# A change to a kernel

A Trainium2 kernel in raw Bass. Each change is traced through the code before it is run; then its result is given, and at the end why.

## The inputs

From the reference program:

~~~python
kernel_name = 'mk_gps_d2_gnn_r64_6ef481'
~~~

The reference program's inputs, by name, type and shape:

~~~text
x: float32 [128, 512]
src: int32 [2048]
dst: int32 [2048]
edge_weight: float32 [2048]
L0_gnn_W_gcn: float32 [2, 512, 512]
L0_gnn_b_gcn: float32 [2, 512]
L0_gnn_W_mlp: float32 [2, 512, 512]
L0_gnn_b_mlp: float32 [2, 512]
L0_mix_Wq: float32 [512, 512]
L0_mix_Wkv: float32 [1024, 512]
L0_ffn_Wg: float32 [512, 8]
L0_ffn_W1: float32 [8, 512, 1024]
L0_ffn_b1: float32 [8, 1024]
L0_ffn_W2: float32 [8, 1024, 512]
L0_ffn_b2: float32 [8, 512]
L1_gnn_W: float32 [512, 512]
L1_gnn_b: float32 [512]
L1_gnn_diffusion_weights: float32 [4]
L1_mix_W_qkv: float32 [512, 1536]
L1_mix_W_out: float32 [512, 512]
L1_mix_b_out: float32 [512]
L1_ffn_gate_w: float32 [512, 16]
L1_ffn_routing_bias: float32 [16]
L1_ffn_w1: float32 [16, 512, 1365]
L1_ffn_w2: float32 [16, 512, 1365]
L1_ffn_w3: float32 [16, 1365, 512]
L1_ffn_sw1: float32 [512, 1365]
L1_ffn_sw2: float32 [512, 1365]
L1_ffn_sw3: float32 [1365, 512]
~~~

## The kernel

This version passes the check below. Parts that the changes do not touch are left out, as marked.

~~~python
import numpy as np
import concourse.bass as bass
from concourse import mybir
ALU = mybir.AluOpType
ACT = mybir.ActivationFunctionType
AX_X = mybir.AxisListType.X
F32 = mybir.dt.float32
F32R = mybir.dt.float32r
I32 = mybir.dt.int32
P = 128
D = 512
KT = D // P
EDGES = 2048
ET = EDGES // P
EQ = 4
HEADS = 8
DH = D // HEADS
PAIRS = HEADS // 2
PW = 2 * (DH + 1)
# ... lines 20 to 22 left out
EG = P // TOP0
GROUPS = E0 // EG
CHUNKS0 = F0 // D
# ... lines 26 to 35 stand in the diff
TINY = 1e-37
def even(n):
    return n + n % 2
def up32(n):
    return -(-n // 32) * 32
def gps_kernel(nc, x, src, dst, edge_weight, gcn_w, gcn_b, mlp_w, mlp_b, wq, wkv, wg0, w1_0, b1_0, w2_0, b2_0,
               gnn_w, gnn_b, diffusion, wqkv, wout, bout, gate_w, gate_b, w1, w2, w3, sw1, sw2, sw3, out):
# ... lines 43 to 51 stand in the diff
    def place(name, shape, dt, at):
        return nc.alloc_sbuf_tensor_at(name, shape, dt, offset=at)
    class Cursor:
        def __init__(self, at):
            self.at = at
        def __call__(self, name, shape, dt=F32):
# ... lines 58 to 66 stand in the diff
    c = Cursor(at_b)
    wq_raw = c("wq_raw", [P, KT, D])
    wkv_raw = c("wkv_raw", [P, 2 * KT, D])
    gcn_w_sb, mlp_w_sb = [], []
# ... lines 71 to 80 stand in the diff
    mlp_b_row = c("mlp_b_row", [1, 2, D])
    c = Cursor(at_c)
    wk_sb = c("wk_sb", [P, KT, D])
    wv_sb = c("wv_sb", [P, KT, D])
    gnn_w_sb = c("gnn_w_sb", [P, KT, D])
    l1_rows = Cursor(c.at)
# ... lines 87 to 103 stand in the diff
    x2 = d("x2", [P, D])
    x3 = x0
    xn = d("xn", [P, D])
    xnT = d("xnT", [P, KT, P])
    xT_hi = d("xT_hi", [P, KT, P], F32R)
    xT_lo = d("xT_lo", [P, KT, P], F32R)
    ident = d("ident", [P, P])
    iota = d("iota", [P, P])
    ones = d("ones", [P, P])
# ... lines 113 to 121 left out
    gate1_w = d("gate1_w", [P, KT, E1])
    gate1_b = d("gate1_b", [1, E1])
# ... lines 124 to 137 left out
    rank0 = d("rank0", [P, EG])
    small = d("small", [P, 8])
    logits1 = d("logits1", [P, E1])
    rank1 = d("rank1", [P, E1])
    weights1 = d("weights1", [P, 1 + E1])
# ... lines 143 to 152 stand in the diff
    v_aug = e("v_aug", [P, HEADS, DH + 1])
    kv_diag = e("kv_diag", [P, PAIRS, PW])
# ... lines 155 to 171 left out
    exT = f("exT", [P, KT, P])
    mid = f("mid", [P, D])
    midT = f("midT", [P, KT, P])
    unit_out = f("unit_out", [P, D])
    assert max(d.at, e.at, f.at) <= nc.sbuf_usable_end, (d.at, e.at)
    ps = nc.alloc_psum_tensor("ps", [P, 8, 512], F32)
    def bank(i):
# ... lines 179 to 184 stand in the diff
        return nc.alloc_semaphore(name)
    ld_x, ld_edges, ld_small, ld_rows = sem("ld_x"), sem("ld_edges"), sem("ld_small"), sem("ld_rows")
# ... lines 187 to 191 left out
    ld_u1 = [[sem(f"ld_u1_{r}{t}") for t in range(KT)] for r in range(2)]
# ... lines 193 to 201 stand in the diff
    var_ready, rstd_ready = sem("var_ready"), sem("rstd_ready")
    deg_ready, dinv_ready = sem("deg_ready"), sem("dinv_ready")
    xn_ready, xnT_ps, xnT_ready = sem("xn_ready"), sem("xnT_ps"), sem("xnT_ready")
# ... lines 205 to 221 left out
    unit_ready, ffn0_ps = sem("unit_ready"), sem("ffn0_ps")
# ... lines 223 to 231 stand in the diff
    def by_tile(w):
        return w.rearrange("(t p) n -> p t n", p=P)
    def row(v):
# ... lines 235 to 240 stand in the diff
        def _(sp):
            for t, v in ((src_i, src), (dst_i, dst), (ew, edge_weight)):
                sp.dma_start(t[:], v.rearrange("(p t) -> p t", t=ET)).then_inc(ld_edges, 16)
            sp.dma_start(x0[:], x).then_inc(ld_x, 16)
            sp.dma_start(wq_raw[:], by_tile(wq)).then_inc(ld_wq, 16)
            for half in range(2):
                sp.dma_start(wkv_raw[:, KT * half:KT * half + KT], by_tile(wkv[D * half:D * half + D])).then_inc(ld_wkv[half], 16)
            for i in range(2):
# ... lines 249 to 257 stand in the diff
            for t in range(KT):
# ... lines 259 to 269 left out
            sp.dma_start(b1_rows[:], b1_0.rearrange("(g j) f -> j g f", j=EG)).then_inc(ld_b, 16)
            sp.dma_start(b2_rows[:], b2_0.rearrange("(g j) h -> j g h", j=EG)).then_inc(ld_b, 16)
# ... lines 272 to 274 left out
            sp.dma_start(gnn_w_sb[:], by_tile(gnn_w)).then_inc(ld_gnn_w, 16)
            def load_qkv(i, dst):
                sp.dma_start(dst[:], by_tile(wqkv[:, D * i:D * i + D])).then_inc(ld_qkv[i], 16)
# ... lines 278 to 286 left out
                        load_w2(g, r, t)
# ... lines 288 to 325 stand in the diff
        @blk.gpsimd
        def _(pool):
            pg = nc.gpsimd
# ... lines 329 to 333 left out
            pg.iota(iota[:], [[1, P]], base=0, channel_multiplier=0, allow_small_or_imprecise_dtypes=True).then_inc(consts, 1)
            pg.memset(neg_half[:], -0.5).then_inc(consts, 1)
# ... lines 336 to 338 left out
            pg.memset(ones[:], 1.0).then_inc(consts, 1)
# ... lines 340 to 343 left out
            pg.affine_select(out=below16[:], in_=below16[:], compare_op=ALU.is_gt, fill=0.0, base=0,
                             pattern=[[1, E1], [-1, E1]], channel_multiplier=0).then_inc(consts, 1)
            then(pg.memset(group_rows[:], 0.0))
            v = group_rows[:].rearrange("p (j t) -> p j t", j=EG)
            pg.affine_select(out=v, in_=v, compare_op=ALU.not_equal, fill=1.0, base=0,
                             pattern=[[-1, EG], [0, TOP0]], channel_multiplier=1).then_inc(consts, 1)
            def rsqrt_var(l):
                pool.wait_ge(var_ready, l + 1)
                pg.tensor_tensor(rstd[:], var_eps[:], neg_half[:], ALU.pow).then_inc(rstd_ready, 1)
            pool.wait_ge(consts, 2)
# ... lines 354 to 361 stand in the diff
            act.dma_start(gcn_b_row[:], gcn_b.rearrange("(a l) n -> a l n", a=1)).then_inc(ld_rows, 16)
            act.dma_start(mlp_b_row[:], mlp_b.rearrange("(a l) n -> a l n", a=1)).then_inc(ld_rows, 16)
            act.dma_start(gate0_w[:], by_tile(wg0)).then_inc(ld_small, 16)
            act.dma_start(gate1_w[:], by_tile(gate_w)).then_inc(ld_small, 16)
            act.dma_start(gate1_b[:], row(gate_b)).then_inc(ld_small, 16)
            act.dma_start(diff_w[:], row(diffusion).to_broadcast([P, 4])).then_inc(ld_small, 16)
            def copy_wT(i):
                act.wait_ge(wT_ps, i + 1)
                a.copy(wT_sb[:, i % KT, D * (i // KT):D * (i // KT) + D], bank(2 + i % 2)).then_inc(wT_ready, 1)
            def exp_q(l):
                act.wait_ge(negq_ready, l + 1)
                a.activation(neg_q[:], neg_q[:], ACT.Exp).then_inc(expq_ready, 1)
            def exp_k(l):
                act.wait_ge(negk_ready, l + 1)
                a.activation(neg_k[:], neg_k[:], ACT.Exp).then_inc(expk_ready, 1)
            def copy_v(l):
                act.wait_ge(v_ps, l + 1)
                a.copy(v_aug[:, :, 0:DH], bank(4).rearrange("p (h v) -> p h v", h=HEADS)).then_inc(v_ready, 1)
            def copy_ah(i):
                act.wait_ge(ah_ps, i + 1)
                a.copy(ahT[:], tiles(1)).then_inc(ah_ready, 1)
            def copy_gcn(layer):
                act.wait_ge(gcn_ps, layer + 1)
                a.copy(gcnT[:], tiles(7)).then_inc(gcn_ready, 1)
# ... lines 386 to 395 left out
            a.copy(xnT[:], tiles(0)).then_inc(xnT_ready, 1)
# ... lines 397 to 408 left out
            a.activation(probs0[:], bank(1)[:, 0:E0], ACT.Exp, bias=small[:, 0:1],
                         accum_out=small[:, 1:2]).then_inc(exp0_ready, 1)
            with act.Fori(0, GROUPS) as g:
                act.wait_ge(gather_ps, g + 1)
                a.copy(exT[:], tiles(1)).then_inc(exT_ready, 1)
                for r in range(CHUNKS0):
                    act.wait_ge(w1_used[r], KT * g + KT)
# ... lines 416 to 484 stand in the diff
            n_seq = [0]
# ... lines 486 to 493 left out
            def normalise(l, x_in):
                dve.wait_ge(rstd_ready, l + 1)
                v.tensor_scalar(xn[:], x_in[:], mean_var[:, 0:1], rstd[:], ALU.subtract, ALU.mult).then_inc(xn_ready, 1)
# ... lines 497 to 499 left out
            def copy_xnT(l, i):
                dve.wait_ge(xnT_ps, l + 1)
                v.tensor_copy(xnT[:], tiles(i)).then_inc(xnT_ready, 1)
            def negative(ready, i, neg, done):
                dve.wait_ge(*ready)
                v.tensor_scalar(neg[:], bank(i), 0.0, None, ALU.min).then_inc(done, 1)
# ... lines 506 to 516 left out
            def keep_diagonal(l):
                dve.wait_ge(kv_ps, l + 1)
                kv = ps[:, 5:7, 0:2 * PW].rearrange("p b (i c) -> p b i c", i=2)
                own = kv_diag[:].rearrange("p (b i) c -> p b i c", i=2)
                for half in range(2):
                    rows, cols = slice(DH * half, DH * half + DH), slice(PW // 2 * half, PW // 2 * half + PW // 2)
                    last = v.tensor_copy(own[rows, :, :, cols], kv[rows, :, :, cols])
                last.then_inc(kv_ready, 1)
            def attended(l):
                dve.wait_ge(att_ps, l + 1)
                o = ps[:, 3:5, 0:2 * PW].rearrange("p b (h c) -> p b h c", h=HEADS // 2)
# ... lines 528 to 530 left out
                v.tensor_tensor(mix[:].rearrange("p (b h c) -> p b h c", b=2, c=DH), o[:, :, :, 0:DH],
                                r.unsqueeze(3).to_broadcast([P, 2, HEADS // 2, DH]), ALU.mult).then_inc(mix_ready, 1)
# ... lines 533 to 549 stand in the diff
            fill_attention()
            v.memset(weights1[:, 0:1], 1.0)
# ... lines 552 to 555 left out
            then(v.tensor_tensor(ew_lo[:], ew[:], ew_hi[:].bitcast(F32), ALU.subtract))
            dve.wait_ge(consts, N_CONSTS)
            cols = iota[:].unsqueeze(1).to_broadcast([P, EQ, P])
            for q in range(ET // EQ):
# ... lines 560 to 567 left out
                v.tensor_tensor(hot[:, :, 1], hot[:, :, 2].bitcast(F32), of_edge(ew_lo), ALU.mult).then_inc(hot_ready, 1)
# ... lines 569 to 627 left out
            with dve.Fori(0, GROUPS) as g:
# ... lines 629 to 634 left out
                own = probs0[:, bass.ds(EG * g, EG)]
# ... lines 636 to 640 left out
                v.tensor_tensor(hot_tok[:], iota[:, 0:TOP0].unsqueeze(1).to_broadcast([P, EG, TOP0]),
                                rank0[:].unsqueeze(2).to_broadcast([P, EG, TOP0]), ALU.is_equal).then_inc(tok_ready, 1)
                dve.wait_ge(tok_ready, g + 1)
                v.tensor_tensor(hot_gate[:], hot_tok[:], own.unsqueeze(2).to_broadcast([P, EG, TOP0]),
                                ALU.mult).then_inc(hot_gate_ready, 1)
                dve.wait_ge(gateT_ps, g + 1)
                v.tensor_copy(scatter[:], bank(0)[:, 0:P]).then_inc(scatter_ready, 1)
                for r in range(CHUNKS0):
                    dve.wait_ge(midT_ps, CHUNKS0 * g + r + 1)
                    v.tensor_copy(midT[:], tiles(5)).then_inc(midT_ready, 1)
            dve.wait_ge(ffn0_ps, GROUPS)
            then(v.tensor_copy(x2[:], bank(7)))
            layernorm(2, x2)
            fill_attention()
# ... lines 655 to 662 stand in the diff
            attended(1)
            dve.wait_ge(gnn1_ps, 1)
# ... lines 665 to 706 stand in the diff
                then(v.reduce_max(small[:, 2:3], logits1[:], AX_X))
                v.tensor_scalar(small[:, 0:1], small[:, 2:3], -1.0, None, ALU.mult).then_inc(negmax1_ready, 1)
            def router():
                other = logits1[:].unsqueeze(1).to_broadcast([P, E1, E1])
                own = logits1[:].unsqueeze(2).to_broadcast([P, E1, E1])
                v.tensor_tensor(rank_t[0][:], other, own, ALU.is_gt)
                then(v.tensor_tensor(rank_t[1][:], other, own, ALU.is_equal))
                then(v.tensor_tensor(rank_t[1][:], rank_t[1][:], below16[:], ALU.mult))
                then(v.tensor_tensor(rank_t[0][:], rank_t[0][:], rank_t[1][:], ALU.add))
                then(v.tensor_reduce(rank1[:], rank_t[0][:], AX_X, ALU.add))
                dve.wait_ge(exp1_ready, 1)
                w = weights1[:, 1:1 + E1]
                then(v.scalar_tensor_tensor(w, rank1[:], float(K1), w, ALU.is_lt, ALU.mult))
# ... lines 720 to 735 stand in the diff
            t_ = nc.tensor
            mm = t_.matmul
            def transpose_x(l, i):
                pe.wait_ge(xn_ready, l + 1)
                for k in range(KT):
                    last = t_.transpose(tiles(i)[:, k], xn[:, P * k:P * k + P], ident[:])
# ... lines 742 to 748 left out
            def project_kv(i, done, w, ks=range(KT)):
                for k in ks:
                    last = mm(bank(i), xnT[:, k], w[:, k], start=(k == 0), stop=(k == KT - 1))
                if KT - 1 in ks:
                    last.then_inc(done, 1)
# ... lines 754 to 770 left out
            def transpose_w(i):
# ... lines 772 to 779 left out
                raw, o0 = (wq_raw, 0) if part == 0 else (wkv_raw, KT * (part - 1))
# ... lines 781 to 876 left out
            with pe.Fori(0, GROUPS) as g:
# ... lines 878 to 882 left out
                for k in range(KT):
                    last = mm(tiles(1)[:, k], xn[:, P * k:P * k + P], hot_tok[:].rearrange("p j t -> p (j t)"), start=True, stop=True)
                last.then_inc(gather_ps, 1)
                pe.wait_ge(hot_gate_ready, g + 1)
                t_.transpose(bank(0)[:, 0:P], hot_gate[:].rearrange("p j t -> p (j t)"), ident[:]).then_inc(gateT_ps, 1)
                pe.wait_ge(exT_ready, g + 1)
                for r in range(CHUNKS0):
                    for k in range(KT):
# ... lines 891 to 897 stand in the diff
                    for k in range(KT):
                        last = t_.transpose(tiles(5)[:, k], mid[:, P * k:P * k + P], ident[:])
                    last.then_inc(midT_ps, 1)
                    pe.wait_ge(midT_ready, CHUNKS0 * g + r + 1)
                    for k in range(KT):
# ... lines 903 to 909 stand in the diff
                pe.wait_ge(scatter_ready, g + 1)
                mm(bank(7), scatter[:], unit_out[:], start=False, stop=True, skip_group_check=True).then_inc(ffn0_ps, 1)
# ... lines 912 to 914 left out
            pe.wait_ge(xnT_ready, 3)
# ... lines 916 to 931 left out
            last.then_inc(gnn1_ps, 1)
            pe.wait_ge(mix_ready, 2)
            for k in range(KT):
                last = t_.transpose(tiles(0)[:, k], mix[:, P * k:P * k + P], ident[:])
# ... lines 936 to 938 left out
            for k in range(KT):
# ... lines 940 to 1033 stand in the diff
        "L1_ffn_routing_bias", "L1_ffn_w1", "L1_ffn_w2", "L1_ffn_w3", "L1_ffn_sw1", "L1_ffn_sw2", "L1_ffn_sw3"]
def kernel(**inputs):
# ... lines 1036 to 1039 left out
    for name in _INS:
        a = np.ascontiguousarray(inputs[name])
        arrays[f"in_{name}"] = a
        args.append(nc.dram_tensor(f"in_{name}", a.shape, mybir.dt.from_np(a.dtype), kind="ExternalInput").ap())
    args.append(nc.dram_tensor("out_x", (P, D), F32, kind="ExternalOutput").ap())
# ... lines 1045 to 1047 left out
~~~

## The check

Each version is built for the chip and then run in the instruction-level simulator with its race detector on. The run must end, and the outputs must be finite and agree with the reference within bounds. A version can fail by a data race, a semaphore race, a deadlock, NaN or inf, wrong values, a read of memory that it has not written, or a refusal by the build. The simulator fills memory that was never written with NaN and refuses most reads of bytes that still belong to an earlier tile.

## Change 1, to the kernel above

~~~diff
--- before.py
+++ after.py
@@ -26,10 +26,16 @@
 E1 = 16
 K1 = 4
 F1 = 1365
+NE = E1 + 1
 CHUNK = [(0, 512), (512, 512), (1024, F1 - 1024)]
 NC = len(CHUNK)
-G_ALL = NC * (E1 + 1)
-SPLIT3 = NC - 1
+FT = -(-F1 // P)
+REST = F1 - (FT - 1) * P
+DOWN = [(0, 3), (3, 3), (6, 3), (9, 2)]
+HT_CHUNK = [(0, 4), (4, 4), (8, 3)]
+UNITS = 2 * KT + len(DOWN)
+PAIRS_N = 6
+SLOT = 3 * D
 LN_EPS = 1e-5
 ATT_EPS = 1e-6
 LEAK = 0.01
@@ -43,9 +49,10 @@
     base = up32(nc.sbuf_base)
     size_a = 2 * EG * KT * D * 4
     at_a = base
-    size_raw = 2 * up32(KT * F1 * 4) + (2 * KT + 3) * D * 4
+    size_up = up32(F1 * 4)
+    size_pair = 2 * SLOT * 4
     at_b = at_a + size_a
-    size_b = max(size_a, size_raw)
+    size_b = size_a
     at_c = at_b + size_b
     size_c = 4 * KT * D * 4
     at_d = at_c + size_c
@@ -58,9 +65,9 @@
             t = place(name, shape, dt, self.at)
             self.at += up32(int(np.prod(shape[1:])) * 4)
             return t
-    unit_w1 = [place("unit_w1_a", [P, KT, EG, D], F32, at_a), place("unit_w1_b", [P, KT, EG, D], F32, at_b)]
-    unit_w2 = [place("unit_w2_a", [P, KT, EG, D], F32, at_a + size_a // 2),
-               place("unit_w2_b", [P, KT, EG, D], F32, at_b + size_a // 2)]
+    tile_w1 = [place("tile_w1_a", [P, KT, EG, D], F32, at_a), place("tile_w1_b", [P, KT, EG, D], F32, at_b)]
+    tile_w2 = [place("tile_w2_a", [P, KT, EG, D], F32, at_a + size_a // 2),
+               place("tile_w2_b", [P, KT, EG, D], F32, at_b + size_a // 2)]
     c = Cursor(at_a + size_a // 2)
     hot_src = [c(f"hot_src{i}", [P, EQ, P], F32R) for i in range(2)]
     hot_dst = [c(f"hot_dst{i}", [P, EQ, 3, P], F32R) for i in range(2)]
@@ -71,10 +78,17 @@
     for i in range(2):
         gcn_w_sb.append(c(f"gcn_w_sb{i}", [P, KT, D]))
         mlp_w_sb.append(c(f"mlp_w_sb{i}", [P, KT, D]))
+    c = Cursor(at_a)
+    w1_raw = [c(f"w1_raw{k}", [P, F1]) for k in range(KT)]
+    w2_raw = [c(f"w2_raw{k}", [P, F1]) for k in range(KT)]
+    at_late = c.at
+    wq_sb = c("wq_sb", [P, KT, D])
+    wout_sb = c("wout_sb", [P, KT, D])
     c = Cursor(at_b)
-    w1_raw = c("w1_raw", [P, KT, F1])
-    w2_raw = c("w2_raw", [P, KT, F1])
-    w3_raw = c("w3_raw", [P, 2 * KT + 3, D])
+    w3_raw = [c(f"w3_raw{u}", [P, n, D]) for u, (_, n) in enumerate(DOWN)]
+    pair_at = [c.at + size_pair * i for i in range(3)] + [at_c, at_c + size_pair, at_late]
+    s_hi = [place(f"s_hi{i}", [P, SLOT], F32R, at) for i, at in enumerate(pair_at)]
+    s_lo = [place(f"s_lo{i}", [P, SLOT], F32R, at + SLOT * 4) for i, at in enumerate(pair_at)]
     c = Cursor(at_c)
     wT_sb = c("wT_sb", [P, KT, 3 * D])
     gcn_b_row = c("gcn_b_row", [1, 2, D])
@@ -87,17 +101,6 @@
     b1_rows = c("b1_rows", [EG, GROUPS, F0])
     gnn_b_row = l1_rows("gnn_b_row", [1, D])
     bout_row = l1_rows("bout_row", [1, D])
-    c = Cursor(at_a)
-    s1 = [[c("s1_hi0", [P, KT, D], F32R), c("s1_lo0", [P, KT, D], F32R)]]
-    s2 = [[c("s2_hi0", [P, KT, D], F32R), c("s2_lo0", [P, KT, D], F32R)]]
-    s3 = [[c("s3_hi0", [P, KT, D], F32R), c("s3_lo0", [P, KT, D], F32R)]]
-    w = Cursor(c.at)
-    s3.append([c("s3_hi1", [P, KT, D], F32R), c("s3_lo1", [P, KT, D], F32R)])
-    wq_sb = w("wq_sb", [P, KT, D])
-    wout_sb = w("wout_sb", [P, KT, D])
-    c = Cursor(at_c)
-    s1.append([c("s1_hi1", [P, KT, D], F32R), c("s1_lo1", [P, KT, D], F32R)])
-    s2.append([c("s2_hi1", [P, KT, D], F32R), c("s2_lo1", [P, KT, D], F32R)])
     d = Cursor(at_d)
     x0 = d("x0", [P, D])
     x1 = d("x1", [P, D])
@@ -143,10 +146,10 @@
     recip = d("recip", [P, HEADS])
     rank_t = [d(f"rank_t{i}", [P, E1, E1]) for i in range(2)]
     at_e = d.at
-    h = [d(f"h{i}", [P, D]) for i in range(2)]
-    act_a = [d(f"act_a{i}", [P, D]) for i in range(2)]
-    hT_32 = d("hT_32", [P, 3, P])
-    hT = [[d(f"hT_hi{i}", [P, KT, P], F32R), d(f"hT_lo{i}", [P, KT, P], F32R)] for i in range(2)]
+    h = d("h", [P, FT * P])
+    act_a = d("act_a", [P, F1])
+    hT_hi = d("hT_hi", [P, FT, P], F32R)
+    hT_lo = d("hT_lo", [P, FT, P], F32R)
     e = Cursor(at_e)
     q_phi = e("q_phi", [P, PAIRS, P])
     k_phi = e("k_phi", [P, D])
@@ -179,6 +182,8 @@
         return ps[:, i, :]
     def tiles(i):
         return ps[:, i, :].rearrange("p (t n) -> p t n", t=KT)
+    def row_of(i):
+        return ps[:, i:i + NC, :].rearrange("p b n -> p (b n)")[:, 0:F1]
     def poly_bank(k):
         return bank(6 - k % 2)[:, 3 * P:4 * P]
     def sem(name):
@@ -193,9 +198,8 @@
     ld_u2 = [[sem(f"ld_u2_{r}{t}") for t in range(KT)] for r in range(2)]
     ld_gnn_w, ld_wout, ld_l1_rows = sem("ld_gnn_w"), sem("ld_wout"), sem("ld_l1_rows")
     ld_qkv = [sem(f"ld_{i}1") for i in ("q", "k", "v")]
-    ld_w1 = [sem(f"ld_w1_{i}") for i in range(NC)]
-    ld_w2 = [sem(f"ld_w2_{i}") for i in range(NC)]
-    ld_w3 = [sem(f"ld_w3_{i}") for i in range(NC)]
+    ld_up = [[sem(f"ld_w{w}_{k}") for k in range(KT)] for w in (1, 2)]
+    ld_down = [sem(f"ld_w3_{u}") for u in range(len(DOWN))]
     consts = sem("consts")
     pool_seq = sem("pool_seq")
     seq = sem("seq")
@@ -223,9 +227,9 @@
     gnn1_ps, mixT_ps, mixT_ready, wout_ps = sem("gnn1_ps"), sem("mixT_ps"), sem("mixT_ready"), sem("wout_ps")
     x_hi_ready, x_lo_ready = sem("x_hi_ready"), sem("x_lo_ready")
     gate1_ps, negmax1_ready, exp1_ready, weights_ready = sem("gate1_ps"), sem("negmax1_ready"), sem("exp1_ready"), sem("weights_ready")
-    s1_hi, s1_lo, s2_hi, s2_lo, s3_hi, s3_lo = (sem(n) for n in ("s1_hi", "s1_lo", "s2_hi", "s2_lo", "s3_hi", "s3_lo"))
-    a_done, b_done, act_ready, h_ready = sem("a_done"), sem("b_done"), sem("act_ready"), sem("h_ready")
-    hT_ps, hT_hi_ready, hT_lo_ready, down_done = sem("hT_ps"), sem("hT_hi_ready"), sem("hT_lo_ready"), sem("down_done")
+    hi_ready, lo_ready, used, pads = sem("hi_ready"), sem("lo_ready"), sem("used"), sem("pads")
+    act_ready, h_ready = sem("act_ready"), sem("h_ready")
+    hT_ps, hT_hi_ready, hT_lo_ready = sem("hT_ps"), sem("hT_hi_ready"), sem("hT_lo_ready")
     out_ready, out_stored = sem("out_ready"), sem("out_stored")
     N_CONSTS = 7
     RANK_STEPS = 4
@@ -235,6 +239,26 @@
         return v.rearrange("(a n) -> a n", a=1)
     w1_0_v = w1_0.rearrange("e (t p) f -> t p e f", p=P)
     w2_0_v = w2_0.rearrange("e (t p) h -> t p e h", p=P)
+    def unit_w1(e, k):
+        return k if isinstance(e, int) and e == 0 else UNITS * e - KT + k
+    def unit_w2(e, k):
+        if isinstance(e, int) and e in (0, NE - 1):
+            return unit_w1(e, KT + k)
+        return UNITS * e - KT + 2 * KT + k
+    def unit_w3(e, u):
+        if isinstance(e, int) and e >= NE - 2:
+            return UNITS * (NE - 1) - KT + KT * (e - NE + 4) + u
+        return UNITS * e + UNITS + u
+    def pair_of_w1(e, k):
+        return (k if isinstance(e, int) and e == 0 else k - KT) % PAIRS_N
+    def pair_of_w2(e, k):
+        if isinstance(e, int) and e in (0, NE - 1):
+            return pair_of_w1(e, KT + k)
+        return (k + KT) % PAIRS_N
+    def pair_of_w3(e, u):
+        if isinstance(e, int) and e >= NE - 2:
+            return (KT * (e - NE + 3) + u) % PAIRS_N
+        return u % PAIRS_N
     block = nc.Block()
     with block as blk:
         @blk.sync
@@ -249,9 +273,9 @@
                 sp.dma_start(gcn_w_sb[i][:], by_tile(gcn_w[i])).then_inc(ld_gcn[i], 16)
                 sp.dma_start(mlp_w_sb[i][:], by_tile(mlp_w[i])).then_inc(ld_mlp[i], 16)
             def load_w1(g, r, t):
-                sp.dma_start(unit_w1[r][:, t], w1_0_v[t, :, bass.ds(EG * g, EG), D * r:D * r + D]).then_inc(ld_u1[r][t], 16)
+                sp.dma_start(tile_w1[r][:, t], w1_0_v[t, :, bass.ds(EG * g, EG), D * r:D * r + D]).then_inc(ld_u1[r][t], 16)
             def load_w2(g, r, t):
-                sp.dma_start(unit_w2[r][:, t], w2_0_v[KT * r + t, :, bass.ds(EG * g, EG), :]).then_inc(ld_u2[r][t], 16)
+                sp.dma_start(tile_w2[r][:, t], w2_0_v[KT * r + t, :, bass.ds(EG * g, EG), :]).then_inc(ld_u2[r][t], 16)
             for t in range(KT):
                 load_w1(0, 0, t)
             sp.wait_ge(hot_used, ET // EQ)
@@ -288,38 +312,55 @@
             sp.wait_ge(w2_used[0], KT * GROUPS)
             load_qkv(0, wq_sb)
             sp.dma_start(wout_sb[:], by_tile(wout)).then_inc(ld_wout, 16)
+            def load_up(raw, landed, w, k):
+                sp.dma_start(raw[k][:], w[P * k:P * k + P, :]).then_inc(landed[k], 16)
+            def load_down(w, u):
+                t0, n = DOWN[u]
+                full = n - 1 if t0 + n == FT else n
+                sp.dma_start(w3_raw[u][:, 0:full], by_tile(w[P * t0:P * (t0 + full), :])).then_inc(ld_down[u], 16)
+                if full < n:
+                    lo, most = P * (t0 + full), REST // 16 * 16
+                    sp.dma_start(w3_raw[u][0:most, full], w[lo:lo + most, :]).then_inc(ld_down[u], 16)
+                    sp.dma_start(w3_raw[u][most:REST, full], w[lo + most:lo + REST, :]).then_inc(ld_down[u], 16)
+            def one(w, i):
+                return w[bass.ds(i, 1)].rearrange("a r n -> (a r) n")
+            def next_w1(e):
+                for k in range(KT):
+                    sp.wait_ge(lo_ready, unit_w1(e - 1, k) + 1)
+                    load_up(w1_raw, ld_up[0], one(w1, e - 1), k)
+            def next_w2(e):
+                for k in range(KT):
+                    sp.wait_ge(lo_ready, unit_w2(e - 1, k) + 1)
+                    load_up(w2_raw, ld_up[1], one(w2, e - 1), k)
+            def next_w3(e):
+                for u in range(len(DOWN)):
+                    sp.wait_ge(lo_ready, unit_w3(e - 1, u) + 1)
+                    load_down(one(w3, e - 1), u)
+            for k in range(KT):
+                load_up(w1_raw, ld_up[0], sw1, k)
+            for k in range(KT):
+                load_up(w2_raw, ld_up[1], sw2, k)
             sp.wait_ge(w1_used[1], KT * GROUPS)
             sp.dma_start(gnn_b_row[:], row(gnn_b)).then_inc(ld_l1_rows, 16)
             sp.dma_start(bout_row[:], row(bout)).then_inc(ld_l1_rows, 16)
-            def load_up(dst, w, j, s):
-                c0, n = CHUNK[j]
-                sp.dma_start(dst[:, :, c0:c0 + n], by_tile(w)[:, :, c0:c0 + n]).then_inc(s[j], 16)
-            def load_down(w, j):
-                c0, n = CHUNK[j]
-                full, rest = n // P, n % P
-                sp.dma_start(w3_raw[:, c0 // P:c0 // P + full], by_tile(w[c0:c0 + full * P, :])).then_inc(ld_w3[j], 16)
-                if rest:
-                    lo, most = c0 + full * P, rest // 16 * 16
-                    sp.dma_start(w3_raw[0:most, c0 // P + full], w[lo:lo + most, :]).then_inc(ld_w3[j], 16)
-                    sp.dma_start(w3_raw[most:rest, c0 // P + full], w[lo + most:lo + rest, :]).then_inc(ld_w3[j], 16)
             sp.wait_ge(w2_used[1], KT * GROUPS)
-            for j in range(NC):
-                load_up(w1_raw, sw1, j, ld_w1)
-                load_up(w2_raw, sw2, j, ld_w2)
-                load_down(sw3, j)
-            def one(w, i):
-                return w[bass.ds(i, 1)].rearrange("a r n -> (a r) n")
-            with sp.Fori(0, E1) as i:
-                for j in range(NC):
-                    sp.wait_ge(s1_lo, NC * i + j + 1)
-                    load_up(w1_raw, one(w1, i), j, ld_w1)
-                    sp.wait_ge(s2_lo, NC * i + j + 1)
-                    load_up(w2_raw, one(w2, i), j, ld_w2)
-                    if j == NC - 1:
-                        sp.wait_ge(down_done, NC * i + j + 1)
-                    else:
-                        sp.wait_ge(s3_lo, SPLIT3 * i + j + 1)
-                    load_down(one(w3, i), j)
+            for u in range(len(DOWN)):
+                if u == len(DOWN) - 1:
+                    sp.wait_ge(pads, 1)
+                load_down(sw3, u)
+            next_w1(1)
+            next_w2(1)
+            next_w1(2)
+            next_w3(1)
+            next_w2(2)
+            with sp.Fori(3, NE - 1) as e:
+                next_w1(e)
+                next_w3(e - 1)
+                next_w2(e)
+            next_w1(NE - 1)
+            next_w2(NE - 1)
+            next_w3(NE - 2)
+            next_w3(NE - 1)
             sp.wait_ge(out_ready, 1)
             sp.dma_start(out, xn[:]).then_inc(out_stored, 16)
             sp.wait_ge(out_stored, 16)
@@ -354,8 +395,20 @@
             rsqrt_var(0)
             pool.wait_ge(deg_ready, 1)
             pg.tensor_tensor(deg[:, 1:2], deg[:, 0:1], neg_half[:], ALU.pow).then_inc(dinv_ready, 1)
-            for l in range(1, 4):
-                rsqrt_var(l)
+            rsqrt_var(1)
+            rsqrt_var(2)
+            def clear_pads(pairs):
+                for i in pairs:
+                    pg.memset(s_hi[i][:, F1:even(F1)].bitcast(F32), 0.0).then_inc(pads, 1)
+                    pg.memset(s_lo[i][:, F1:even(F1)].bitcast(F32), 0.0).then_inc(pads, 1)
+            pool.wait_ge(ffn0_ps, GROUPS)
+            pg.memset(w3_raw[-1][:, DOWN[-1][1] - 1], 0.0).then_inc(pads, 1)
+            clear_pads(range(3))
+            pool.wait_ge(gnn1_ps, 1)
+            clear_pads(range(3, 5))
+            rsqrt_var(3)
+            pool.wait_ge(wout_ps, 1)
+            clear_pads(range(5, PAIRS_N))
         @blk.scalar
         def _(act):
             a = nc.scalar
@@ -416,69 +469,88 @@
                     a.activation(mid[:], bank(3 + r), ACT.Gelu).then_inc(mid_ready, 1)
                 act.wait_ge(w2_used[1], KT * g + KT)
                 a.copy(unit_out[:], bank(2)).then_inc(unit_ready, 1)
-            def up_hi(s, raw, landed, stage, used, done):
-                c0, n = s.cols
-                act.wait_ge(landed[s.j], 16 * (s.expert + 1))
-                if s.n > 1:
-                    act.wait_ge(used, s.g - 1)
-                a.copy(stage[s.par][0][:, :, 0:n], raw[:, :, c0:c0 + n]).then_inc(done, 1)
-            def down_hi(s):
-                if s.whole:
-                    return
-                act.wait_ge(ld_w3[s.j], 16 * (s.expert + 1))
-                if s.n > 1:
-                    act.wait_ge(down_done, s.g - 1)
-                a.copy(s3[s.par][0][:], w3_raw[:, s.t0:s.t0 + KT]).then_inc(s3_hi, 1)
-            def silu(s):
-                act.wait_ge(a_done, s.g + 1)
-                if s.n > 1:
-                    act.wait_ge(h_ready, s.g - 1)
-                n = s.cols[1]
-                a.activation(act_a[s.par][:, 0:n], bank(s.par)[:, 0:n], ACT.Silu).then_inc(act_ready, 1)
-            def hT_hi(s):
-                act.wait_ge(hT_ps, s.g + 1)
-                if s.whole:
-                    a.copy(hT_32[:, 0:s.full], tiles(4 + s.par)[:, 0:s.full])
-                    a.copy(hT_32[0:s.rest, s.full], tiles(4 + s.par)[0:s.rest, s.full]).then_inc(hT_hi_ready, 1)
-                else:
-                    a.copy(hT[s.par][0][:], tiles(4 + s.par)).then_inc(hT_hi_ready, 1)
-            def chunk(n, i=None):
-                s = Step(n, i)
-                if n > 1 and not s.last:
-                    up_hi(s, w1_raw, ld_w1, s1, a_done, s1_hi)
-                if n > 1:
-                    hT_hi(Step(n - 2, i))
-                if n > 1 and not s.last:
-                    up_hi(s, w2_raw, ld_w2, s2, b_done, s2_hi)
-                if n == 1:
-                    act.wait_ge(negmax1_ready, 1)
-                    a.activation(weights1[:, 1:1 + E1], logits1[:], ACT.Exp, bias=small[:, 0:1]).then_inc(exp1_ready, 1)
-                silu(Step(n - 1, i))
-                if n > 1:
-                    down_hi(Step(n - 1, i))
+            def hi_up(g, pair, raw, landed, e):
+                act.wait_ge(landed, 16 * (e + 1))
+                if not (isinstance(g, int) and g < PAIRS_N):
+                    act.wait_ge(used, g - PAIRS_N + 1)
+                a.copy(s_hi[pair][:, 0:F1], raw[:]).then_inc(hi_ready, 1)
+            def hi_w1(e, k):
+                hi_up(unit_w1(e, k), pair_of_w1(e, k), w1_raw[k], ld_up[0][k], e)
+            def hi_w2(e, k):
+                hi_up(unit_w2(e, k), pair_of_w2(e, k), w2_raw[k], ld_up[1][k], e)
+            def hi_w3(e, u):
+                t0, n = DOWN[u]
+                act.wait_ge(ld_down[u], (48 if t0 + n == FT else 16) * (e + 1))
+                act.wait_ge(used, unit_w3(e, u) - PAIRS_N + 1)
+                a.copy(s_hi[pair_of_w3(e, u)][:, 0:n * D], w3_raw[u][:].rearrange("p t n -> p (t n)")).then_inc(hi_ready, 1)
+            def silu(e):
+                act.wait_ge(used, unit_w1(e, KT - 1) + 1)
+                if not (isinstance(e, int) and e == 0):
+                    act.wait_ge(h_ready, e)
+                a.activation(act_a[:], row_of(0), ACT.Silu).then_inc(act_ready, 1)
+            def hT_to_hi(e, c):
+                act.wait_ge(hT_ps, NC * e + c + 1)
+                t0, n = HT_CHUNK[c]
+                a.copy(hT_hi[:, t0:t0 + n], tiles(NC + c)[:, 0:n]).then_inc(hT_hi_ready, 1)
             copy_ah(2)
             act.wait_ge(ffn0_ps, GROUPS)
-            up_hi(Step(0), w1_raw, ld_w1, s1, a_done, s1_hi)
+            hi_w1(0, 0)
             exp_k(1)
-            up_hi(Step(0), w2_raw, ld_w2, s2, b_done, s2_hi)
+            hi_w1(0, 1)
             copy_v(1)
             exp_q(1)
-            down_hi(Step(0))
+            hi_w1(0, 2)
             act.wait_ge(gnn1_ps, 1)
-            up_hi(Step(1), w1_raw, ld_w1, s1, a_done, s1_hi)
-            up_hi(Step(1), w2_raw, ld_w2, s2, b_done, s2_hi)
+            hi_w1(0, 3)
+            hi_w2(0, 0)
+            act.wait_ge(wout_ps, 1)
+            hi_w2(0, 1)
             act.wait_ge(xnT_ps, 4)
             a.copy(xT_hi[:], tiles(4)).then_inc(x_hi_ready, 1)
-            for n in range(1, NC):
-                chunk(n)
-            with act.Fori(0, E1 // 2 - 1) as i:
-                for n in range(NC, 3 * NC):
-                    chunk(n, i)
-            for n in range(NC, 3 * NC):
-                chunk(n, E1 // 2 - 1)
-            hT_hi(Step(G_ALL - 2))
-            silu(Step(G_ALL - 1))
-            hT_hi(Step(G_ALL - 1))
+            hi_w2(0, 2)
+            hi_w2(0, 3)
+            act.wait_ge(negmax1_ready, 1)
+            a.activation(weights1[:, 1:1 + E1], logits1[:], ACT.Exp, bias=small[:, 0:1]).then_inc(exp1_ready, 1)
+            def body(e):
+                for k in range(KT):
+                    hi_w1(e, k)
+                    if k == 1 and isinstance(e, int) and e == 1:
+                        silu(0)
+                hi_w3(e - 1, 0)
+                hi_w3(e - 1, 1)
+                hi_w3(e - 1, 2)
+                hT_to_hi(e - 1, 0)
+                hi_w3(e - 1, 3)
+                hT_to_hi(e - 1, 1)
+                hi_w2(e, 0)
+                hT_to_hi(e - 1, 2)
+                hi_w2(e, 1)
+                silu(e)
+                hi_w2(e, 2)
+                hi_w2(e, 3)
+            body(1)
+            with act.Fori(2, NE - 1) as e:
+                body(e)
+            last = NE - 1
+            for k in range(KT):
+                hi_w1(last, k)
+            hi_w2(last, 0)
+            hi_w2(last, 1)
+            hi_w2(last, 2)
+            hT_to_hi(last - 1, 0)
+            hi_w2(last, 3)
+            hT_to_hi(last - 1, 1)
+            hi_w3(last - 1, 0)
+            hT_to_hi(last - 1, 2)
+            hi_w3(last - 1, 1)
+            silu(last)
+            hi_w3(last - 1, 2)
+            hi_w3(last - 1, 3)
+            for u in range(len(DOWN)):
+                hi_w3(last, u)
+            for c, u in ((0, 1), (1, 2), (2, 3)):
+                act.wait_ge(used, unit_w3(last - 1, u) + 1)
+                hT_to_hi(last, c)
         @blk.vector
         def _(dve):
             v = nc.vector
@@ -533,17 +605,19 @@
             def leaky(layer):
                 dve.wait_ge(leak_ready, layer + 1)
                 v.tensor_tensor(gnn[:], bank(0), leak[:], ALU.max).then_inc(gnn_ready, 1)
-            def up_lo(s, raw, stage, hi_done, done):
-                c0, n = s.cols
-                dve.wait_ge(hi_done, s.g + 1)
-                hi, lo = stage[s.par]
-                v.tensor_tensor(lo[:, :, 0:n], raw[:, :, c0:c0 + n], hi[:, :, 0:n].bitcast(F32), ALU.subtract).then_inc(done, 1)
-            def down_lo(s):
-                if s.whole:
-                    return
-                dve.wait_ge(s3_hi, s.g3 + 1)
-                hi, lo = s3[s.par]
-                v.tensor_tensor(lo[:], w3_raw[:, s.t0:s.t0 + KT], hi[:].bitcast(F32), ALU.subtract).then_inc(s3_lo, 1)
+            def lo_up(g, pair, raw):
+                dve.wait_ge(hi_ready, g + 1)
+                v.tensor_tensor(s_lo[pair][:, 0:F1], raw[:], s_hi[pair][:, 0:F1].bitcast(F32), ALU.subtract).then_inc(lo_ready, 1)
+            def lo_w1(e, k):
+                lo_up(unit_w1(e, k), pair_of_w1(e, k), w1_raw[k])
+            def lo_w2(e, k):
+                lo_up(unit_w2(e, k), pair_of_w2(e, k), w2_raw[k])
+            def lo_w3(e, u):
+                n = DOWN[u][1] * D
+                dve.wait_ge(hi_ready, unit_w3(e, u) + 1)
+                pair = pair_of_w3(e, u)
+                v.tensor_tensor(s_lo[pair][:, 0:n], w3_raw[u][:].rearrange("p t n -> p (t n)"),
+                                s_hi[pair][:, 0:n].bitcast(F32), ALU.subtract).then_inc(lo_ready, 1)
             def fill_attention():
                 v.memset(kv_diag[:], 0.0)
                 v.memset(v_aug[:, :, DH:DH + 1], 1.0)
@@ -655,8 +729,8 @@
             copy_xnT(2, 0)
             negative_k(1)
             phi_k(1)
-            up_lo(Step(0), w1_raw, s1, s1_hi, s1_lo)
-            up_lo(Step(0), w2_raw, s2, s2_hi, s2_lo)
+            lo_w1(0, 0)
+            lo_w1(0, 1)
             negative_q(1)
             phi_q(1)
             keep_diagonal(1)
@@ -665,42 +739,27 @@
             v.scalar_tensor_tensor(x1[:], bank(7), 0.0, x2[:], ALU.max, ALU.add)
             dve.wait_ge(mixT_ps, 1)
             v.tensor_copy(mixT[:], tiles(0)).then_inc(mixT_ready, 1)
-            down_lo(Step(0))
+            lo_w1(0, 2)
+            lo_w1(0, 3)
+            v.memset(h[:, F1:FT * P], 0.0)
             dve.wait_ge(wout_ps, 1)
             then(v.tensor_tensor(x3[:], bank(1), x1[:], ALU.add))
             layernorm(3, x3)
             dve.wait_ge(x_hi_ready, 1)
             v.tensor_tensor(xT_lo[:], tiles(4), xT_hi[:].bitcast(F32), ALU.subtract).then_inc(x_lo_ready, 1)
             copy_xnT(3, 4)
-            def gated(s):
-                dve.wait_ge(act_ready, s.g + 1)
-                dve.wait_ge(b_done, s.g + 1)
-                if s.n > 1:
-                    dve.wait_ge(hT_ps, s.g - 1)
-                n = s.cols[1]
-                v.scalar_tensor_tensor(h[s.par][:, 0:n], act_a[s.par][:, 0:n], weights1[:, bass.ds(s.expert, 1)],
-                                       bank(2 + s.par)[:, 0:n], ALU.mult, ALU.mult).then_inc(h_ready, 1)
-            def hT_lo(s):
-                if s.whole:
-                    return
-                dve.wait_ge(hT_hi_ready, s.g + 1)
-                hi, lo = hT[s.par]
-                v.tensor_tensor(lo[:], tiles(4 + s.par), hi[:].bitcast(F32), ALU.subtract).then_inc(hT_lo_ready, 1)
-            def chunk(n, i=None):
-                s = Step(n, i)
-                if not s.last:
-                    up_lo(s, w1_raw, s1, s1_hi, s1_lo)
-                if n == 1:
-                    router_max()
-                if n == 2:
-                    router()
-                if n > 1:
-                    hT_lo(Step(n - 2, i))
-                if not s.last:
-                    up_lo(s, w2_raw, s2, s2_hi, s2_lo)
-                gated(Step(n - 1, i))
-                if n > 1:
-                    down_lo(Step(n - 1, i))
+            def gated(e):
+                dve.wait_ge(act_ready, e + 1)
+                dve.wait_ge(used, unit_w2(e, KT - 1) + 1)
+                if not (isinstance(e, int) and e == 0):
+                    dve.wait_ge(hT_ps, NC * e)
+                v.scalar_tensor_tensor(h[:, 0:F1], act_a[:], weights1[:, bass.ds(e, 1)], row_of(NC),
+                                       ALU.mult, ALU.mult).then_inc(h_ready, 1)
+            def hT_to_lo(e, c):
+                dve.wait_ge(hT_hi_ready, NC * e + c + 1)
+                t0, n = HT_CHUNK[c]
+                v.tensor_tensor(hT_lo[:, t0:t0 + n], tiles(NC + c)[:, 0:n], hT_hi[:, t0:t0 + n].bitcast(F32),
+                                ALU.subtract).then_inc(hT_lo_ready, 1)
             def router_max():
                 dve.wait_ge(gate1_ps, 1)
                 then(v.tensor_copy(logits1[:], bank(7)[:, 0:E1]))
@@ -720,16 +779,48 @@
                 then(v.tensor_reduce(small[:, 6:7], w, AX_X, ALU.add))
                 then(v.reciprocal(small[:, 7:8], small[:, 6:7]))
                 then(v.tensor_scalar(w, w, small[:, 7:8], None, ALU.mult))
-            for n in range(1, NC):
-                chunk(n)
-            with dve.Fori(0, E1 // 2 - 1) as i:
-                for n in range(NC, 3 * NC):
-                    chunk(n, i)
-            for n in range(NC, 3 * NC):
-                chunk(n, E1 // 2 - 1)
-            hT_lo(Step(G_ALL - 2))
-            gated(Step(G_ALL - 1))
-            dve.wait_ge(down_done, G_ALL)
+            lo_w2(0, 0)
+            lo_w2(0, 1)
+            router_max()
+            lo_w2(0, 2)
+            lo_w2(0, 3)
+            router()
+            def body(e):
+                for k in range(KT):
+                    lo_w1(e, k)
+                gated(e - 1)
+                lo_w3(e - 1, 0)
+                lo_w3(e - 1, 1)
+                hT_to_lo(e - 1, 0)
+                lo_w3(e - 1, 2)
+                hT_to_lo(e - 1, 1)
+                lo_w3(e - 1, 3)
+                hT_to_lo(e - 1, 2)
+                for k in range(KT):
+                    lo_w2(e, k)
+            body(1)
+            with dve.Fori(2, NE - 1) as e:
+                body(e)
+            last = NE - 1
+            for k in range(KT):
+                lo_w1(last, k)
+            gated(last - 1)
+            lo_w2(last, 0)
+            lo_w2(last, 1)
+            hT_to_lo(last - 1, 0)
+            lo_w2(last, 2)
+            hT_to_lo(last - 1, 1)
+            lo_w2(last, 3)
+            hT_to_lo(last - 1, 2)
+            for u in range(len(DOWN)):
+                lo_w3(last - 1, u)
+            lo_w3(last, 0)
+            gated(last)
+            for u in range(1, len(DOWN)):
+                lo_w3(last, u)
+            for c in range(NC):
+                hT_to_lo(last, c)
+            dve.wait_ge(used, unit_w3(last, len(DOWN) - 1) + 1)
             v.tensor_tensor(xn[:], bank(6), x3[:], ALU.add).then_inc(out_ready, 1)
         @blk.tensor
         def _(pe):
@@ -891,7 +982,7 @@
                         pe.wait_ge(ld_u1[r][k], 16 * (g + 1))
                         for j in range(EG):
                             own = slice(TOP0 * j, TOP0 * j + TOP0)
-                            last = mm(bank(3 + r)[own], exT[:, k, own], unit_w1[r][:, k, j], start=False, stop=True,
+                            last = mm(bank(3 + r)[own], exT[:, k, own], tile_w1[r][:, k, j], start=False, stop=True,
                                       skip_group_check=True)
                         last.then_inc(w1_used[r], 1)
                     pe.wait_ge(mid_ready, CHUNKS0 * g + r + 1)
@@ -903,7 +994,7 @@
                         pe.wait_ge(ld_u2[r][k], 16 * (g + 1))
                         for j in range(EG):
                             own = slice(TOP0 * j, TOP0 * j + TOP0)
-                            last = mm(bank(2)[own], midT[:, k, own], unit_w2[r][:, k, j], start=False, stop=True,
+                            last = mm(bank(2)[own], midT[:, k, own], tile_w2[r][:, k, j], start=False, stop=True,
                                       skip_group_check=True)
                         last.then_inc(w2_used[r], 1)
                 pe.wait_ge(unit_ready, g + 1)
@@ -940,94 +1031,90 @@
                 last = mm(bank(1), mixT[:, k], wout_sb[:, k], start=False, stop=(k == KT - 1))
             last.then_inc(wout_ps, 1)
             transpose_x(3, 4)
-            def up(s, stage, i, lo_done, free, done):
-                n = even(s.cols[1])
-                if s.last:
-                    raw, landed = (w1_raw, ld_w1) if stage is s1 else (w2_raw, ld_w2)
-                    c0, n = s.cols
-                    pe.wait_ge(landed[s.j], 16 * (s.expert + 1))
-                    pe.wait_ge(free, s.g - 1)
-                    for k in range(KT):
-                        last = mm(bank(i + s.par)[:, 0:n], xnT[:, k], raw[:, k, c0:c0 + n], start=(k == 0), stop=(k == KT - 1))
-                    last.then_inc(done, 1)
-                    return
-                pe.wait_ge(lo_done, s.g + 1)
-                if s.n > 1:
-                    pe.wait_ge(free, s.g - 1)
-                hi, lo = stage[s.par]
+            def up(g, pair, i, k):
+                pe.wait_ge(lo_ready, g + 1)
+                hi, lo = s_hi[pair], s_lo[pair]
+                for c0, n in CHUNK:
+                    for w in (hi, lo):
+                        mm(bank(i + c0 // D)[:, 0:even(n)], xT_hi[:, k], w[:, c0:c0 + even(n)], start=(k == 0 and w is hi), stop=False)
+                if isinstance(g, int) and g == 0:
+                    pe.wait_ge(x_lo_ready, 1)
+                for c0, n in CHUNK:
+                    last = mm(bank(i + c0 // D)[:, 0:even(n)], xT_lo[:, k], hi[:, c0:c0 + even(n)], start=False, stop=(k == KT - 1))
+                last.then_inc(used, 1)
+            def up_w1(e, k):
+                if k == 0 and not (isinstance(e, int) and e == 0):
+                    pe.wait_ge(act_ready, e)
+                up(unit_w1(e, k), pair_of_w1(e, k), 0, k)
+            def up_w2(e, k):
+                if k == 0 and not (isinstance(e, int) and e == 0):
+                    pe.wait_ge(hT_lo_ready, NC * e)
+                up(unit_w2(e, k), pair_of_w2(e, k), NC, k)
+            def transpose_h(e, c):
+                pe.wait_ge(h_ready, e + 1)
+                t0, n = HT_CHUNK[c]
+                for t in range(n):
+                    last = t_.transpose(tiles(NC + c)[:, t], h[:, P * (t0 + t):P * (t0 + t) + P], ident[:])
+                last.then_inc(hT_ps, 1)
+            def down(e, u):
+                pe.wait_ge(lo_ready, unit_w3(e, u) + 1)
+                pair = pair_of_w3(e, u)
+                t0, n = DOWN[u]
+                for i in range(n):
+                    t = t0 + i
+                    if u == 0 and i == 0 or t % KT == 0:
+                        pe.wait_ge(hT_lo_ready, NC * e + t // KT + 1)
+                    rows = REST if t == FT - 1 else P
+                    for a, w in ((hT_hi, s_hi), (hT_hi, s_lo), (hT_lo, s_hi)):
+                        first = isinstance(e, int) and e == 0 and t == 0 and a is hT_hi and w is s_hi
+                        final = isinstance(e, int) and e == NE - 1 and t == FT - 1 and a is hT_lo
+                        last = mm(bank(6), a[0:rows, t], w[pair][0:rows, D * i:D * i + D], start=first, stop=final)
+                last.then_inc(used, 1)
+            pe.wait_ge(pads, 2 * PAIRS_N + 1)
+            pe.wait_ge(x_hi_ready, 1)
+            for k in range(KT):
+                up_w1(0, k)
+                if k == 1:
+                    pe.wait_ge(xnT_ready, 4)
+                    for j in range(KT):
+                        mm(bank(7)[:, 0:E1], xnT[:, j], gate1_w[:, j], start=(j == 0), stop=False)
+                    mm(bank(7)[:, 0:E1], ones[0:1, :], gate1_b[:], start=False, stop=True).then_inc(gate1_ps, 1)
+            for k in range(KT):
+                up_w2(0, k)
+            def body(e):
+                up_w1(e, 0)
+                up_w1(e, 1)
+                transpose_h(e - 1, 0)
+                up_w1(e, 2)
+                transpose_h(e - 1, 1)
+                up_w1(e, 3)
+                transpose_h(e - 1, 2)
+                for u in range(len(DOWN)):
+                    down(e - 1, u)
                 for k in range(KT):
-                    for xT, w in ((xT_hi, hi), (xT_hi, lo), (xT_lo, hi)):
-                        last = mm(bank(i + s.par)[:, 0:n], xT[:, k], w[:, k, 0:n], start=(k == 0 and w is hi and xT is xT_hi),
-                                  stop=(k == KT - 1 and xT is xT_lo))
-                last.then_inc(done, 1)
-            def transpose_h(s):
-                pe.wait_ge(h_ready, s.g + 1)
-                if s.n > 1:
-                    before = s.before
-                    if before.whole:
-                        pe.wait_ge(hT_hi_ready, before.g + 1)
-                    else:
-                        pe.wait_ge(hT_lo_ready, before.g3 + 1)
-                for k in range(s.tiles):
-                    rows = min(P, s.cols[1] - P * k)
-                    last = t_.transpose(tiles(4 + s.par)[0:rows, k], h[s.par][:, P * k:P * k + rows], ident[:])
-                last.then_inc(hT_ps, 1)
-            def down(s):
-                if s.whole:
-                    pe.wait_ge(hT_hi_ready, s.g + 1)
-                    pe.wait_ge(ld_w3[s.j], 48 * (s.expert + 1))
-                    for k in range(s.tiles):
-                        rows = min(P, s.cols[1] - P * k)
-                        last = mm(bank(6), hT_32[0:rows, k], w3_raw[0:rows, s.t0 + k], start=False,
-                                  stop=(s.last and k == s.tiles - 1))
-                else:
-                    pe.wait_ge(hT_lo_ready, s.g3 + 1)
-                    pe.wait_ge(s3_lo, s.g3 + 1)
-                    (h_hi, h_lo), (w_hi, w_lo) = hT[s.par], s3[s.par]
-                    for k in range(KT):
-                        for a, w in ((h_hi, w_hi), (h_hi, w_lo), (h_lo, w_hi)):
-                            last = mm(bank(6), a[:, k], w[:, k], start=(s.first and k == 0 and a is h_hi and w is w_hi),
-                                      stop=False)
-                last.then_inc(down_done, 1)
-            def chunk(n, i=None):
-                s = Step(n, i)
-                up(s, s1, 0, s1_lo, act_ready, a_done)
-                if n > 0:
-                    transpose_h(Step(n - 1, i))
-                up(s, s2, 2, s2_lo, h_ready, b_done)
-                if n > 0:
-                    down(Step(n - 1, i))
-            pe.wait_ge(x_lo_ready, 1)
-            for n in range(NC):
-                chunk(n)
-                if n == 0:
-                    pe.wait_ge(xnT_ready, 4)
-                    for k in range(KT):
-                        mm(bank(7)[:, 0:E1], xnT[:, k], gate1_w[:, k], start=(k == 0), stop=False)
-                    mm(bank(7)[:, 0:E1], ones[0:1, :], gate1_b[:], start=False, stop=True).then_inc(gate1_ps, 1)
-            with pe.Fori(0, E1 // 2 - 1) as i:
-                for n in range(NC, 3 * NC):
-                    chunk(n, i)
-            for n in range(NC, 3 * NC):
-                chunk(n, E1 // 2 - 1)
-            transpose_h(Step(G_ALL - 1))
-            down(Step(G_ALL - 1))
-class Step:
-    def __init__(self, n, i=None):
-        self.n = n
-        self.g = n if i is None else 2 * NC * i + n
-        self.expert = n // NC if i is None else 2 * i + n // NC
-        self.j = n % NC
-        self.par = n % 2
-        self.cols = CHUNK[self.j]
-        self.full, self.rest = self.cols[1] // P, self.cols[1] % P
-        self.tiles = self.full + (self.rest > 0)
-        self.t0 = self.cols[0] // P
-        self.whole = self.j >= SPLIT3
-        self.g3 = SPLIT3 * self.expert + self.j
-        self.before = Step(n - 2, i) if n > 1 else None
-        self.first = i is None and n == 0
-        self.last = isinstance(self.g, int) and self.g == G_ALL - 1
+                    up_w2(e, k)
+            body(1)
+            with pe.Fori(2, NE - 1) as e:
+                body(e)
+            last_e = NE - 1
+            up_w1(last_e, 0)
+            up_w1(last_e, 1)
+            transpose_h(last_e - 1, 0)
+            up_w1(last_e, 2)
+            transpose_h(last_e - 1, 1)
+            up_w1(last_e, 3)
+            transpose_h(last_e - 1, 2)
+            for k in range(KT):
+                up_w2(last_e, k)
+            down(last_e - 1, 0)
+            down(last_e - 1, 1)
+            transpose_h(last_e, 0)
+            down(last_e - 1, 2)
+            transpose_h(last_e, 1)
+            down(last_e - 1, 3)
+            transpose_h(last_e, 2)
+            for u in range(len(DOWN)):
+                down(last_e, u)
 _INS = ["x", "src", "dst", "edge_weight", "L0_gnn_W_gcn", "L0_gnn_b_gcn", "L0_gnn_W_mlp", "L0_gnn_b_mlp",
         "L0_mix_Wq", "L0_mix_Wkv", "L0_ffn_Wg", "L0_ffn_W1", "L0_ffn_b1", "L0_ffn_W2", "L0_ffn_b2", "L1_gnn_W",
         "L1_gnn_b", "L1_gnn_diffusion_weights", "L1_mix_W_qkv", "L1_mix_W_out", "L1_mix_b_out", "L1_ffn_gate_w",
~~~

### Trace

1. The hunks in order.
- Constants: NE=17, FT=11, REST=85, UNITS=12, PAIRS_N=6, SLOT=1536; `Step` goes.
- `size_b` becomes `size_a`; `unit_w1/2` is renamed `tile_w1/2`.
- Raw w1/w2 go to region a, `w3_raw` to b; six hi/lo pairs sit in b, c and at `at_late`.
- `h`, `act_a`, `hT_hi`, `hT_lo` become single full-width buffers overlaying `e`.
- `row_of(i)` spans three banks.
- Semaphores `hi_ready`, `lo_ready`, `used`, `pads`, `ld_up`, `ld_down` replace the per-chunk ones.
- SP loads, Pool pads, ACT hi copies, DVE lo copies and the PE schedule are rewritten.

2. Regions. A raw row is up32(5460)=5472 bytes. Region a holds 8×5472=43776, so `at_late`=at_a+43776; `wq_sb` and `wout_sb` end at 60160 and pair 5 (12288) ends at 56064. With EG=4, size_a is 65536. Region b holds 22528 of `w3_raw` plus 3×12288, which is 59392. Region c's pairs 3 and 4 end at 24576, exactly where `l1_rows` begins, so the bias rows survive. The working tail grows from 17920 to 22368 bytes while size_b drops by 704 (for EG=4). The deciding cursor lines are left out, so the total cannot be formed; this stays a modest build risk.

3. Is each overlay free at its first write? The w1/w2 raw loads follow `sp.wait_ge(w2_used[0], KT * GROUPS)`. PE finishes the r=0 w1 matmuls before the r=0 w2 ones, so both a tiles are dead. `w3_raw` loads follow `w2_used[1]`. Pairs 0-2 are written by ACT and Pool after `ffn0_ps`, pairs 3-4 after `gnn1_ps`, pair 5 after `wout_ps`, when wq and wout have been read. The lo writes follow `hi_ready`, so they inherit those orders.

4. `v.memset(h[:, F1:FT * P], 0.0)` touches at_e+5460..5632. By printed order `q_phi` is 0..2048, `k_phi` ..4096, `v_aug` 4096..6176. So it lands in `v_aug`. DVE has passed `mixT_ps`, and PE had finished its attention matmuls before that transpose. No live reader remains.

5. Pads. Pool increments: 1 + 2×3 + 2×2 + 2×1 = 13, and PE waits `2 * PAIRS_N + 1`=13. Column 1365 is read because even(341)=342. Later `hi_w3` overwrites it with finite w3 data; the extra output column 341 of bank 2 or 5 is outside `[0:F1]`. The zeroed last tile of `w3_raw[3]` has rows 0:80 and 80:85 loaded after `pads` ≥1; rows 85..127 stay zero when `hi_w3` copies all 128. Can a different increment meet that wait? The memset of `w3_raw` is Pool's first pads increment, and every other one comes from the same queue. The Trainium skill's warning about Q7 cores concerns a following Pool instruction that reads another core's partitions; these memsets write disjoint bytes.

6. Unit numbers. w1(0)=0..3, w2(0)=4..7, w1(1)=8..11, w3(0)=12..15, w2(1)=16..19, w1(2)=20..23. Middle e=8: w1=92..95, w3(7)=96..99, w2(8)=100..103. At e=15: w1=176..179, w3(14)=180..183, w2=184..187. Last: w1(16)=188..191, w2(16)=192..195, w3(15)=196..199, w3(16)=200..203. ACT, DVE and PE each go through exactly this order. Pairs modulo 6: w1(8,0): (0-4)%6=2 and 92%6=2; w2(16,0): 0 and 192%6=0; w3(15,0): 4 and 196%6=4; w3(16,0): 8%6=2 and 200%6=2. All agree.

7. Reuse of a pair: ACT waits `used >= g - 5`, so unit g-6 is consumed. DVE's lo follows `hi_ready`, g+1. Units 0..5 skip the wait on first use. Reuse of raw: SP waits `lo_ready` of the previous expert's same unit; lo follows hi, so both reads are over. The landed counts are 16(e+1), and 48(e+1) for the three-DMA unit, each full before the next load is issued.

8. PSUM banks. w1 uses 0-2, w2 and the transposes 3-5, down 6, gate 7. Silu(e) reads 0-2 after `used` passes w1(e,3); PE re-enters after `act_ready, e`. Gated reads 3-5 after w2(e,3); the transposes wait `h_ready`, and up_w2(e+1) waits `hT_lo_ready` 3(e+1). Bank 4 also holds x3's transpose: `xnT_ready, 4` is waited before up_w2(0). Banks 0-2 are free because x3 was formed before `xn_ready` 4. Accumulation starts per bank on k=0 hi only; bank 6 starts only at e=0, t=0. The gate group in bank 7 shares no bank with the open groups.

9. Is `hT_hi` overwritten while down still reads? In body(e), chunk 0 follows `hi_w3(e-1,2)`, whose wait is used ≥12e-3, after w1(e,0) and so after down(e-2). In the tail, ACT waits used ≥198, 199, 200 before chunks 0, 1, 2. Chunk 0 (t 0-3) was read by u=0,1, chunk 1 (4-7) by u=1,2, chunk 2 (8-10) by u=2,3. Covered. Down's own waits at t=0, 4, 8 ask 3e+1, +2, +3.

10. Deadlock, first trip. ACT u8 needs used 3, u9 needs 4, then silu(0) needs 4. u14 needs used 9, that is up_w1(1,0), which needs act_ready 1: given. hT chunk 0 needs PE past u9 and gated(0), which needs used 8. u18 needs used 13: down(0,0), lo_ready 13 and hT_lo 1, both earlier on DVE. Router: ACT u7 needs used 2; the gate follows u1; `negmax1_ready` comes after lo u5. No cycle.

11. Tail. u194 needs used 189, up_w1(16,0) with act_ready 16: silu(15) done. silu(16) needs used 192. u198 needs 193, up_w2(16,0) with hT_lo 48, which DVE gives after lo u195. u203 needs used 198; PE reaches it before transpose_h(16,0). gated(16) needs used 196 and act_ready 17; lo u200 ahead of it needs only hi 201, whose ACT wait is used 195. SP: next_w3(15) comes after lo 188, next_w3(16) after 197..200. It drains to used=204, the final DVE wait.

12. Operands. The three-bank reads by ACT and DVE are contiguous 1365 fp32; the skill's errata page allows reading several banks in one instruction. Gated has one PSUM input, in line with the PSUM page. Matmuls stay at ≤512 columns in one bank, F32R widths 512 and 342; the last tile takes K=85 on both operands. `weights1` column 0 is 1.0, column e pairs with `w1[e-1]`.

13. Weighing: no fault follows from the printed lines. The riskiest new access is the reuse of the single `hT_hi` at the tail, closed by `act.wait_ge(used, unit_w3(last - 1, u) + 1)`. Residual risk is the unformed space total and builder rules on the bitcast pad memsets. The forecast is that it passes.

Verdict before the run: it passes the check (chance of passing: 80 in 100).

### Result

The version passed the check. It also gave the right result on a Trainium2 chip.

## Why change 1 passed

A near version read memory that it had not written, or went out of bounds:

~~~text
RuntimeError: Attempt to read data for sbuf tensor s_hi0_77 (id: 34) accessed memory that's potentially conflicting with
  - tile_w1_b_50 (line 60, 
~~~

From that version to this one:

~~~diff
--- before.py
+++ after.py
@@ -228,5 +228,5 @@
     x_hi_ready, x_lo_ready = sem("x_hi_ready"), sem("x_lo_ready")
     gate1_ps, negmax1_ready, exp1_ready, weights_ready = sem("gate1_ps"), sem("negmax1_ready"), sem("exp1_ready"), sem("weights_ready")
-    hi_ready, lo_ready, used = sem("hi_ready"), sem("lo_ready"), sem("used")
+    hi_ready, lo_ready, used, pads = sem("hi_ready"), sem("lo_ready"), sem("used"), sem("pads")
     act_ready, h_ready = sem("act_ready"), sem("h_ready")
     hT_ps, hT_hi_ready, hT_lo_ready = sem("hT_ps"), sem("hT_hi_ready"), sem("hT_lo_ready")
@@ -346,4 +346,6 @@
             sp.wait_ge(w2_used[1], KT * GROUPS)
             for u in range(len(DOWN)):
+                if u == len(DOWN) - 1:
+                    sp.wait_ge(pads, 1)
                 load_down(sw3, u)
             next_w1(1)
@@ -394,6 +396,18 @@
             pool.wait_ge(deg_ready, 1)
             pg.tensor_tensor(deg[:, 1:2], deg[:, 0:1], neg_half[:], ALU.pow).then_inc(dinv_ready, 1)
-            for l in range(1, 4):
-                rsqrt_var(l)
+            rsqrt_var(1)
+            rsqrt_var(2)
+            def clear_pads(pairs):
+                for i in pairs:
+                    pg.memset(s_hi[i][:, F1:even(F1)].bitcast(F32), 0.0).then_inc(pads, 1)
+                    pg.memset(s_lo[i][:, F1:even(F1)].bitcast(F32), 0.0).then_inc(pads, 1)
+            pool.wait_ge(ffn0_ps, GROUPS)
+            pg.memset(w3_raw[-1][:, DOWN[-1][1] - 1], 0.0).then_inc(pads, 1)
+            clear_pads(range(3))
+            pool.wait_ge(gnn1_ps, 1)
+            clear_pads(range(3, 5))
+            rsqrt_var(3)
+            pool.wait_ge(wout_ps, 1)
+            clear_pads(range(5, PAIRS_N))
         @blk.scalar
         def _(act):
@@ -1057,4 +1071,5 @@
                         last = mm(bank(6), a[0:rows, t], w[pair][0:rows, D * i:D * i + D], start=first, stop=final)
                 last.then_inc(used, 1)
+            pe.wait_ge(pads, 2 * PAIRS_N + 1)
             pe.wait_ge(x_hi_ready, 1)
             for k in range(KT):
~~~

The easiest place to break is the odd width of the last chunk. `CHUNK` ends in 341 columns, but `up` reads `w[:, c0:c0 + even(n)]`, columns 1024 to 1365. ACT and DVE fill only `s_hi[pair][:, 0:F1]` and `s_lo[pair][:, 0:F1]`, so column 1365 has no writer on a pair's first use. In this version `clear_pads` writes it for all six pairs, each group after the wait that frees its region. PE holds at `pe.wait_ge(pads, 2 * PAIRS_N + 1)`, and 1 + 6 + 4 + 2 = 13 increments exist.

The near version had neither. `s_hi0` begins 22528 bytes into region b, inside `tile_w1_b`, and its column 1365 still belonged to that tile. That is the conflict the message names. The reader is likely the first `up` matmul, since the DVE read of `s_hi` stops at F1.

The same edit zeroes the last tile of `w3_raw[3]`, whose rows 85 to 127 no load fills though the copy takes all 128. `sp.wait_ge(pads, 1)` puts that memset before the loads.

The deciding rule is the simulator's refusal of bytes that belong to an earlier tile, shown by the message. By the code, in `up` column 1365 feeds only output column 341 of bank 2 or 5, outside `row_of`, and `down` reads only `REST` rows of the last tile. The near version on a chip: not run.

The trace in hindsight. The forecast was right. Step 5 decided it: it found that column 1365 is read, counted 13 pad increments against the PE wait, and followed rows 85 to 127 through the full copy. It did not say what those bytes held before, which is what the near run shows. Step 13 named the tail reuse of `hT_hi` as the riskiest access instead; that access is covered, with waits of 198, 199 and 200. Step 2 took EG=4 and left the space total open because cursor lines are left out; the successful build settles that doubt and the one over the bitcast pad memsets.

To carry over. When a staging buffer is laid over an older tile and matmuls read it at a rounded-up width, compare the read width with every writer's width on the first use of each slot, and check that a wait orders the pad write before that read.
